# A change to a kernel

A Trainium2 kernel in raw Bass. Each change is traced through the code before it is run; then its result is given, and at the end why.

## The inputs

From the reference program:

~~~python
kernel_name = 'mk_conv_attn_hybrid_d2_conv_nchw256_r4_12e807'
~~~

The reference program's inputs, by name, type and shape:

~~~text
x: float32 [4, 64, 16, 16]
L0_conv_w1: float32 [16, 64]
L0_conv_gamma: float32 [16]
L0_conv_beta: float32 [16]
L0_conv_mean: float32 [16]
L0_conv_var: float32 [16]
L0_conv_w2: float32 [196, 16]
L0_conv_b2: float32 [196]
L0_conv_wp: float32 [64, 64]
L1_attn_Wq: float32 [64, 512]
L1_attn_Wk: float32 [64, 512]
L1_attn_Wv: float32 [64, 512]
L1_attn_Wo: float32 [512, 64]
L1_ffn_Wr: float32 [64, 8]
L1_ffn_br: float32 [8]
L1_ffn_W1: float32 [8, 64, 128]
L1_ffn_b1: float32 [8, 128]
L1_ffn_W2: float32 [8, 128, 64]
L1_ffn_b2: float32 [8, 64]
L1_ffn_gamma: float32 [64]
L1_ffn_beta: float32 [64]
~~~

## The kernel

This version passes the check below. Parts that the changes do not touch are left out, as marked.

~~~python
from contextlib import ExitStack
import concourse.bass as bass
from concourse import mybir
F32 = mybir.dt.float32
BF16 = mybir.dt.bfloat16
U32 = mybir.dt.uint32
ALU = mybir.AluOpType
ACT = mybir.ActivationFunctionType
AX = mybir.AxisListType
P = 128
B, C, H, W = 4, 64, 16, 16
HW = H * W
BH = B // 2
TOK = P
NS = HW // TOK
NT = BH * NS * 2
NQ = BH * NS
K = 7
PAD = K // 2
GC = 16
G = C // GC
CR = C // 4
QUAD = 32
GPAIR = QUAD // GC
HP = H // 2
WINR = K + 1
TAP0 = 2 * W - 1
TAPS = TAP0 + P + 1
EDGES = [*range(PAD), *range(W - PAD, W)]
YBLK = 4
WB = W // YBLK
YROWS = [(1, 1), (1, 2), (1, 3), None, (2, 1), (2, 2), (3, 1)]
PART1, PART2, PART3 = slice(0, 4 * CR), slice(4 * CR, 6 * CR), slice(6 * CR, 7 * CR)
BIAS0 = 7 * CR
GRP = C // 2
HEADS = 8
EXP = 8
FF = 128
TOPK = 2
CAPACITY = -(-B * HW * 5 // (4 * EXP))
EPS = 1e-5
BANK = 512
NBANK = 8
F_BN, F_MASK, F_W1, F_PICK = 0, 4, 6, 6 + 2 * CR
F_GROUP = F_PICK + 4 * CR
F_END = F_GROUP + P
C_ID, C_BLK, C_MEAN = 0, P, 2 * P
C_ROW = C_MEAN + 1
C_HALF = C_ROW + C
C_SIGN = C_HALF + B
C_OFFS = C_SIGN + B * TOPK
C_END = C_OFFS + B * TOPK
HH = HEADS // 2
VC = C + 1
WARM = {"start": 7, "stats": 2, "bands": 1, "norm1": 3, "gram": 1, "scores": 1,
        "deviations": 4, "softmax": 1, "values": 1, "m": 2, "output": 2, "norm2": 1,
        "logits": 2, "loads": 3, "scaled": 2, "two_best": 3, "choice": 2, "expert": 1, "sample": 2, "norm3": 5}
CHUNKS = [
    ("gn0", "V"), ("gn1", "V"), ("y", "A"), ("x0", "A"), ("x1", "A"), ("x2", "A"), ("ys0", "V"), ("ys1", "V"), ("ys2", "V"), ("ys3", "V"), ("x3", "A"),
    ("w0", "V"), ("w1", "V"), ("w2", "A"), ("w3", "A"), ("w4", "V"), ("w5", "A"), ("w6", "V"), ("w7", "A"),
    ("t0", "O"), ("t1", "O"), ("t2", "O"), ("t3", "O"), ("d0", "V"), ("d1", "V"), ("d2", "V"), ("d3", "V"),
    ("gram", "V"), ("eT", "A"), ("gq0", "V"), ("gq1", "A"), ("gm", "V"), ("attn0", "V"), ("attn1", "V"), ("rows", "A"), ("avar", "A"),
    ("o0", "O"), ("o1", "O"), ("v00", "V"), ("v01", "V"), ("v10", "V"), ("v11", "V"), ("m", "V"), ("o2", "O"), ("o3", "O"),
    ("t2T", "A"), ("fsum", "V"), ("fT", "A"), ("logits", "V"), ("loads", "V"),
    ("h0", "A"), ("h1", "A"), ("h2", "A"), ("h3", "A"), ("gates", "V"), ("h4", "A"), ("h5", "A"),
    ("h6", "A"), ("h7", "A"), ("ffn0", "V"), ("ffn1", "V"), ("ffn2", "V"), ("ffn3", "V"), ("nT0", "V"), ("nT1", "V"),
]
INDEX = {name: j for j, (name, _) in enumerate(CHUNKS)}
FIRST = [(t, k, l) for t in range(BH) for l in range(2) for k in range(TOPK)]
E_ACT = [("product", 0), ("product", 1), ("read", 0), ("root", 0), ("product", 2), ("read", 1), ("apply", 0), ("root", 1),
         ("product", 3), ("read", 2), ("apply", 1), ("root", 2), ("read", 3), ("apply", 2), ("root", 3), ("apply", 3)]
E_DVE = [("product", 0), ("product", 1), ("stats", 0), ("moments", 0), ("product", 2), ("invert", 0), ("shift", 0), ("stats", 1),
         ("apply", 0), ("moments", 1), ("product", 3), ("invert", 1), ("shift", 1), ("stats", 2), ("apply", 1), ("moments", 2),
         ("invert", 2), ("shift", 2), ("stats", 3), ("apply", 2), ("moments", 3), ("invert", 3), ("shift", 3), ("apply", 3)]
def reads_until(j):
    return sum(1 for _, r in CHUNKS[:j + 1] if r == CHUNKS[j][1])
def build(nc, d, out):
    with ExitStack() as ctx:
        def sb(name, shape, dt=F32):
            return ctx.enter_context(nc.sbuf_tensor(name, shape, dt))
        def sem(name):
            return ctx.enter_context(nc.semaphore(name))
        consts = sb("consts", [P, C_END])
        ident = consts[:, C_ID:C_ID + P]
        blk = consts[:, C_BLK:C_BLK + P]
# ... lines 86 to 88 left out
        w1d = front[:, F_W1:F_W1 + 2 * CR]
        ypick = front[:, F_PICK:F_PICK + 4 * CR].bitcast(BF16).rearrange("p (l r) -> p l r", l=2)
        group = front[:, F_GROUP:F_GROUP + P]
        meanw = consts[:, C_MEAN:C_MEAN + 1]
        half_of = consts[:, C_HALF:C_HALF + B]
        sign_of = consts[0:B, C_SIGN:C_SIGN + B * TOPK]
        offs_of = consts[0:B, C_OFFS:C_OFFS + B * TOPK]
# ... lines 96 to 98 left out
        zeros = sb("zeros", [P, BANK], BF16)
        bn_t = sb("bn_t", [P, 7])
        w2r = sb("w2r", [P, G * K * K])
        w2a = sb("w2a", [P, G * K * K], BF16)
        w2d = sb("w2d", [P, G * K * K])
        w2b = sb("w2b", [P, G * K * K], BF16)
        w2c = sb("w2c", [P, G, K, K], BF16)
        wpg = sb("wpg", [P, GPAIR, 2, C])
        wq = sb("wq", [P, HEADS * C])
        wk = sb("wk", [P, HEADS, 2, C])
        wvT = sb("wvT", [P, HEADS, VC])
# ... lines 110 to 127 left out
        yc = sb("yc", [P, W, 2, 2, BH * HP], BF16)
        xw = sb("xw", [P, BH, HP, P])
        wt = sb("wt", [P, 2, BH, HP, 2, G, W])
        dsb = sb("dsb", [P, GPAIR, BH, H, W])
        t = sb("t", [P, NT, C])
        e = sb("e", [P, NT, C])
        eT = sb("eT", [P, BH, HW])
        gram = sb("gram", [P, BH, P])
        gq = sb("gq", [P, BH, HEADS, C])
        ac = sb("ac", [P, HEADS, BH, C])
        asq = sb("asq", [P, HEADS, BH, C])
        gm = sb("gm", [P, BH, HEADS, 2])
# ... lines 140 to 146 left out
        wks = sb("wks", [P, HEADS, 2])
        wkm = sb("wkm", [P, HEADS, 2])
# ... lines 149 to 174 left out
        norms = {k: (sb(k + "_st", [P, NT, 6]), sb(k + "_mv", [P, NT, 2]), sb(k + "_sd", [P, NT]), sb(k + "_nb", [P, NQ])) for k in "efn"}
        ps = ctx.enter_context(nc.psum_tensor("ps", [P, NBANK, BANK], F32))
        def bank(name):
            return ps[:, INDEX[name] % NBANK, :]
        written = sem("psum_written")
        read_v = sem("psum_read_by_vector")
        read_a = sem("psum_read_by_scalar")
        read_o = sem("psum_sums_read_by_scalar")
        v_seq = sem("vector_steps")
        dma = {k: sem("loaded_" + k) for k in ("const", "x", "xg", "front", "w2", "wp", "wq", "wk", "wv", "wo", "wr", "w_ffn", "fb1", "fb2", "gb", "br")}
        stored = sem("stored")
        const = {k: sem("made_" + k) for k in ("wk", "wks", "taps", "gram", "m", "xp", "ones", "eps", "zeros", "bias_rows")}
        made = {k: sem("done_" + k) for k in (
            "taps", "e", "wqs", "wks", "wqm", "wkm", "wqc", "wkc", "prob", "f", "gate", "w1s", "w2s", "b2s", "n", "bn_std", "e_g", "e_nb", "attn_in", "f_g", "n_g",
            "e_rs", "f_rs", "n_rs", "f_nb", "n_nb", "attn_out", "e_var", "e_std", "f_var", "f_std", "n_var", "n_std", "result",
            "tap_parts", "score_deviations_inverted", "row_sums_inverted", "residual_bias", "values_weighted", "group_variances", "group_deviations", "products_read_by_scalar",
            "gram_read_by_scalar", "scores_squared", "score_deviations", "m_read_by_scalar",
            "exp_first", "row_sum_inverted", "scaled_first_softmax", "two_best", "exp_second", "gate_difference", "gate_tanh",
            "gate_rows", "choice", "channel_moments",
            "bn_scale_shift", "reduction_parts", "w2_first", "w2_rest", "w2_second", "group_scales", "score_sums")}
        block = ctx.enter_context(nc.Block())
        def wait_chunk(eng, name):
            eng.wait_ge(written, INDEX[name] + 1)
        def wait_read(eng, name):
            j = INDEX[name]
            eng.wait_ge({"V": read_v, "A": read_a, "O": read_o}[CHUNKS[j][1]], reads_until(j))
        def involution_reads(eng, copy, names, read):
            for name in names:
                wait_chunk(eng, name)
                src = bank(name)
                i = int(name[1:])
                if name[0] == "x":
                    t_, q = divmod(4 * i, HP)
                    copy(xw[:, t_, q:q + 4, :], src).then_inc(read, 1)
                else:
                    g, w0 = i % G, 8 * (i // G)
                    copy(wt[:, :, :, :, :, g, w0:w0 + 8].rearrange("p l t q r w -> p (l t q) r w"),
                         src.rearrange("p (w r q) -> p q r w", w=8, r=2)).then_inc(read, 1)
        def read_product(eng, copy, i, quads, done):
            t_, s = divmod(i, NS)
            wait_chunk(eng, f"d{i}")
            for q in quads:
                r = slice(q * QUAD, (q + 1) * QUAD)
                g = q * GPAIR % G
                ins = copy(dsb[r, :, t_, 8 * s:8 * s + 8, :].rearrange("p g h w -> p h g w"),
                           bank(f"d{i}")[r, :].rearrange("p (h g w) -> p h g w", h=8, g=G)[:, :, g:g + GPAIR, :])
            ins.then_inc(done, 1)
        def choice(eng, b):
            return nc.values_load_multi_w_load_instructions(
                pick[b:b + 1, :], engines=[eng.engine], min_val=0, max_val=EXP - 1,
                skip_runtime_bounds_check_because="pick keeps the low three bits only, so it is below EXP")[1]
        def edge_taps(copy, v, done):
            w = EDGES[v - 1]
            lo, hi = max(0, PAD - w), min(K, W + PAD - w)
            at = TAP0 - PAD
            dst = taps[:, :, v, at:at + K * W].rearrange("p g (i j) -> p g i j", j=W)[:, :, :, lo:hi]
            copy(dst, w2c[:, :, :, lo:hi]).then_inc(done, 1)
        def high_half(ap):
            return ap.bitcast(BF16).rearrange("p (n two) -> p n two", two=2)[:, :, 1]
        @block.sync
        def _(sp):
            sp.dma_start(front[:, :], d["front"]).then_inc(dma["front"], 16)
            sp.dma_start(w2r[:, :], d["w2r"]).then_inc(dma["w2"], 16)
            sp.dma_start(x[:, :, :], d["x"].rearrange("(t u) c h w -> (u c) t (h w)", t=BH)).then_inc(dma["x"], 16)
            sp.dma_start(wpg[:, :, :, :], d["wpg"]).then_inc(dma["wp"], 16)
            for l in range(2):
                sp.dma_start(wq[l * C:(l + 1) * C, :], d["L1_attn_Wq"]).then_inc(dma["wq"], 16)
            sp.wait_ge(const["wk"], 1)
            for l in range(2):
                sp.dma_start(wk[l * C:(l + 1) * C, :, l, :], d["L1_attn_Wk"].rearrange("c (h e) -> c h e", h=HEADS)).then_inc(dma["wk"], 16)
            sp.dma_start(wvT[:, :, :], d["wvT"]).then_inc(dma["wv"], 16)
            sp.dma_start(fb1T[:, :], d["b1T"]).then_inc(dma["fb1"], 16)
            sp.dma_start(wo[:, :, :], d["wo"]).then_inc(dma["wo"], 16)
            for l in range(2):
                sp.dma_start(gb[l * C:(l + 1) * C, 0:1], d["L1_ffn_gamma"].rearrange("(c o) -> c o", o=1)).then_inc(dma["gb"], 16)
                sp.dma_start(gb[l * C:(l + 1) * C, 1:2], d["L1_ffn_beta"].rearrange("(c o) -> c o", o=1)).then_inc(dma["gb"], 16)
            for l in range(2):
# ... lines 252 to 258 left out
        def _(pool):
            def zero(ap, name):
                return pool.memset(ap, 0.0).then_inc(const[name], 1)
# ... lines 262 to 275 left out
            zero(m[:, :, :, :], "m")
            pool.wait_ge(made["wks"], 2)
            pool.tensor_scalar(wkm[:, :, :], wks[:, :, :], 1.0 / C, None, ALU.mult).then_inc(made["wkm"], 1)
            pool.wait_ge(made["wkm"], 1)
            for l in range(2):
                half = slice(l * C, (l + 1) * C)
                pool.tensor_tensor(wk[half, :, l, :], wk[half, :, l, :], wkm[half, :, l].unsqueeze(2).to_broadcast([C, HEADS, C]), ALU.subtract).then_inc(made["wkc"], 1)
            pool.wait_ge(made["wkc"], 2)
            pool.wait_ge(made["wqs"], 1)
            pool.tensor_scalar(wqm[:, :], wqs[:, :], 1.0 / C, None, ALU.mult).then_inc(made["wqm"], 1)
            pool.wait_ge(made["wqm"], 1)
            pool.tensor_tensor(wqc[:, :].rearrange("p (h d) -> p h d", h=HEADS), wq[:, :].rearrange("p (h d) -> p h d", h=HEADS),
                               wqm[:, :].unsqueeze(2).to_broadcast([P, HEADS, C]), ALU.subtract).then_inc(made["wqc"], 1)
            pool.wait_ge(made["f"], NQ)
            pool.wait_ge(made["f_g"], NQ)
            for i in range(BH):
                pool.wait_ge(made["b2s"], i + 1)
                pool.tensor_tensor(fb[:, 4 * i:4 * i + 4, :].rearrange("p (s l) c -> p s (l c)", s=NS), f[:, 4 * i:4 * i + 4, :].rearrange("p (s l) c -> p s (l c)", s=NS),
                                   b2s[:, 2 * i:2 * i + 2, :].rearrange("p l c -> p (l c)").unsqueeze(1).to_broadcast([P, NS, P]), ALU.add).then_inc(made["residual_bias"], 1)
        @block.scalar
        def _(act):
            act.dma_start(xg[:, :], d["x"].rearrange("b (g r) h w -> (b g) (r h w)", r=2)).then_inc(dma["xg"], 16)
            act.dma_start(consts[:, :], d["consts"]).then_inc(dma["const"], 16)
            act.preload_act_table(ACT.Sqrt)
            def copy(dst, src):
                return act.activation(dst, src, ACT.Copy)
            def root(k, i):
                _, mv, sd, _ = norms[k]
                act.wait_ge(made[k + "_var"], i + 1)
                act.activation(sd[:, 2 * i:2 * i + 2], mv[:, 2 * i:2 * i + 2, 1], ACT.Sqrt, bias=eps[:, :]).then_inc(made[k + "_std"], 1)
            def apply(k, dst, src, i):
                _, _, sd, nb = norms[k]
                j = 2 * i + 1
                act.wait_ge(made[k + "_nb"], i + 1)
                act.activation(dst[:, j, :], src[:, j, :], ACT.Identity, scale=sd[:, j:j + 1], bias=nb[:, i:i + 1]).then_inc(made[k + "_g"], 1)
            def read_input(i):
                act.wait_ge(made["attn_in"], i + 1)
                copy(t[:, 2 * i:2 * i + 2, :], bank(f"t{i}")[:, 0:P]).then_inc(read_o, 1)
            def read_output(i):
                act.wait_ge(made["attn_out"], i + 1)
                copy(t2[:, 2 * i:2 * i + 2, :], bank(f"o{i}")[:, 0:P]).then_inc(read_o, 1)
            act.wait_ge(const["eps"], 1)
            act.wait_ge(dma["front"], 16)
            act.activation(bn_t[:, 0:1], bnv[:, 3:4], ACT.Sqrt, bias=eps[:, :]).then_inc(made["bn_std"], 1)
            act.wait_ge(made["channel_moments"], 1)
            act.activation(gd[:, 0:1], gmv[:, 1:2], ACT.Sqrt, bias=eps[:, :]).then_inc(made["group_deviations"], 1)
            act.wait_ge(dma["w2"], 16)
            copy(w2a[:, :], w2r[:, :]).then_inc(made["w2_first"], 1)
            act.wait_ge(made["w2_rest"], 1)
            copy(w2b[:, :], w2d[:, :]).then_inc(made["w2_second"], 1)
            act.wait_ge(made["bn_scale_shift"], 1)
            wait_chunk(act, "y")
            act.activation(yf[:, :, :, :], bank("y").rearrange("p (o v) -> p o v", v=P)[:, 0, :].rearrange("p (q r w) -> p w r q", r=2, w=WB), ACT.Relu,
                           bias=bn_t[:, 5:6], scale=bn_t[:, 6:7]).then_inc(read_a, 1)
            act.wait_ge(made["tap_parts"], 1)
            act.wait_ge(const["taps"], 2)
            for v in (3, 4, 6):
                edge_taps(copy, v, made["taps"])
            involution_reads(act, copy, [c for c, r in CHUNKS[INDEX["x0"]:INDEX["w7"] + 1] if r == "A"], read_a)
            for step, i in E_ACT:
                if step == "product":
                    read_product(act, copy, i, (2, 3), made["products_read_by_scalar"])
                elif step == "read":
                    read_input(i)
                elif step == "root":
                    root("e", i)
                else:
                    apply("e", e, t, i)
            act.wait_ge(const["gram"], 1)
            wait_chunk(act, "gram")
            copy(gram[C:, :, C:], bank("gram")[C:, 0:BH * P].rearrange("p (t q) -> p t q", t=BH)[:, :, C:]).then_inc(made["gram_read_by_scalar"], 1)
            wait_chunk(act, "eT")
            copy(eT[:, :, :], bank("eT")).then_inc(read_a, 1)
            wait_chunk(act, "gq1")
            copy(gq[:, :, HH:, :], bank("gq1").rearrange("p (t h e) -> p t h e", t=BH, h=HH)).then_inc(read_a, 1)
            for i in range(2):
                wait_chunk(act, f"attn{i}")
                act.activation(asq[:, HH * i:HH * (i + 1), :, :], bank(f"attn{i}"), ACT.Square).then_inc(made["scores_squared"], 1)
            wait_chunk(act, "rows")
            act.activation(rsq[:, :, :, :], bank("rows")[0:C, 0:HEADS * BH * 2], ACT.Square).then_inc(read_a, 1)
            wait_chunk(act, "avar")
            act.activation(asd[:, :, :], bank("avar")[:, 0:HEADS * BH], ACT.Sqrt, bias=eps[:, :]).then_inc(read_a, 1)
            act.preload_act_table(ACT.Exp)
            for i in range(2):
                wait_read(act, f"attn{i}")
                act.activation(prob[:, HH * i:HH * (i + 1), :, :], ac[:, HH * i:HH * (i + 1), :, :], ACT.Exp).then_inc(made["prob"], 1)
            act.preload_act_table(ACT.Sqrt)
            act.wait_ge(const["m"], 1)
            wait_chunk(act, "m")
            copy(m[C:, :, 1, :], bank("m")[C:, 0:BH * C].rearrange("p (t j) -> p t j", t=BH)).then_inc(made["m_read_by_scalar"], 1)
            for i in range(NQ):
                read_output(i)
# ... lines 368 to 409 left out
        def _(dve):
            steps = [0]
            def mark(ins):
                steps[0] += 1
                ins.then_inc(v_seq, 1)
            def after_mark():
                dve.wait_ge(v_seq, steps[0])
            def link(ins):
                mark(ins)
                after_mark()
            def newton(cases):
                for r, _, tmp in cases:
                    ins = dve.tensor_tensor(tmp, r, r, ALU.mult)
                link(ins)
                for _, v, tmp in cases:
                    ins = dve.scalar_tensor_tensor(tmp, tmp, -0.5, v, ALU.mult, ALU.mult)
                link(ins)
                for r, _, tmp in cases:
                    ins = dve.scalar_tensor_tensor(r, tmp, 1.5, r, ALU.add, ALU.mult)
                link(ins)
            counted = {}
            def stats(k, src, i):
                for j in (2 * i, 2 * i + 1):
                    ins = dve.bn_stats(norms[k][0][:, j, :], src[:, j, :])
                mark(ins)
                counted[k, i] = steps[0]
            def moments(k, i):
                st, mv, _, _ = norms[k]
                dve.wait_ge(v_seq, counted[k, i])
                dve.bn_aggr(mv[:, 2 * i, :], st[:, 2 * i, :])
                dve.bn_aggr(mv[:, 2 * i + 1, :], st[:, 2 * i + 1, :]).then_inc(made[k + "_var"], 1)
            def invert(k, i):
                sd = norms[k][2][:, 2 * i:2 * i + 2]
                dve.wait_ge(made[k + "_std"], i + 1)
                dve.reciprocal(sd, sd).then_inc(made[k + "_rs"], 1)
            def shift(k, i):
                _, mv, sd, nb = norms[k]
                j = 2 * i + 1
                dve.wait_ge(made[k + "_var"], i + 1)
                dve.wait_ge(made[k + "_rs"], i + 1)
                dve.scalar_tensor_tensor(nb[:, i:i + 1], mv[:, j, 0:1], -1.0, sd[:, j:j + 1], ALU.mult, ALU.mult).then_inc(made[k + "_nb"], 1)
            def apply(k, dst, src, i, tiles=1):
                _, mv, sd, _ = norms[k]
                dve.wait_ge(made[k + "_var"], i + 1)
                dve.wait_ge(made[k + "_rs"], i + 1)
                for j in range(2 * i, 2 * i + tiles):
                    ins = dve.tensor_scalar(dst[:, j, :], src[:, j, :], mv[:, j, 0:1], sd[:, j:j + 1], ALU.subtract, ALU.mult)
                ins.then_inc(made[k], 1)
            def add_output(i):
                dve.wait_ge(made["residual_bias"], i // NS + 1)
                wait_chunk(dve, f"ffn{i}")
                dve.tensor_tensor(u[:, 2 * i:2 * i + 2, :].rearrange("p i c -> p (i c)"), bank(f"ffn{i}")[:, 0:P],
                                  fb[:, 2 * i:2 * i + 2, :].rearrange("p i c -> p (i c)"), ALU.add).then_inc(read_v, 1)
# ... lines 463 to 498 left out
            dve.scalar_tensor_tensor(w2c[:, :, :, :].rearrange("p g i j -> p (g i j)"), w2b[:, :], mask[:, 1:2], w2d[:, :], ALU.mult, ALU.add).then_inc(made["tap_parts"], 1)
# ... lines 500 to 514 left out
            involution_reads(dve, dve.tensor_copy, mine, read_v)
            dve.wait_ge(dma["wq"], 32)
            dve.wait_ge(dma["wk"], 32)
            dve.reduce_sum(wqs[:, :], wq[:, :].rearrange("p (h e) -> p h e", h=HEADS), AX.X).then_inc(made["wqs"], 1)
            dve.wait_ge(const["wks"], 1)
            for l in range(2):
                r = slice(l * C, (l + 1) * C)
                dve.reduce_sum(wks[r, :, l], wk[r, :, l, :], AX.X).then_inc(made["wks"], 1)
            for step, i in E_DVE:
                if step == "product":
                    read_product(dve, dve.tensor_copy, i, (0, 1), read_v)
                elif step == "stats":
                    wait_read(dve, f"t{i}")
                    stats("e", t, i)
                elif step == "moments":
                    moments("e", i)
                elif step == "invert":
                    invert("e", i)
                elif step == "shift":
                    shift("e", i)
                else:
                    apply("e", e, t, i)
            dve.wait_ge(const["gram"], 1)
            wait_chunk(dve, "gram")
            gr_ps = bank("gram")[:, 0:BH * P].rearrange("p (t q) -> p t q", t=BH)
            dve.tensor_copy(gram[0:C, :, 0:C], gr_ps[0:C, :, 0:C]).then_inc(read_v, 1)
            wait_chunk(dve, "gq0")
            dve.tensor_copy(gq[:, :, 0:HH, :], bank("gq0").rearrange("p (t h e) -> p t h e", t=BH, h=HH)).then_inc(read_v, 1)
            wait_chunk(dve, "gm")
            dve.tensor_copy(gm[:, :, :, :], bank("gm")[:, 0:BH * HEADS * 2].rearrange("p (t h l) -> p t h l", t=BH, l=2)).then_inc(read_v, 1)
            for i in range(2):
                dve.wait_ge(made["scores_squared"], i + 1)
# ... lines 547 to 621 left out
            def result(i):
                wait_read(dve, "t2T")
                dve.wait_ge(dma["gb"], 64)
                wait_chunk(dve, f"nT{i}")
                dve.scalar_tensor_tensor(res[:, i, :], bank(f"nT{i}")[:, 0:HW], gb[:, 0:1], t2T[:, i, :], ALU.mult, ALU.add).then_inc(made["result"], 1)
# ... lines 627 to 641 left out
        def _(pe):
            def begin(name):
                j = INDEX[name]
                if j >= NBANK:
                    wait_read(pe, CHUNKS[j - NBANK][0])
                return bank(name)
            def mm(dst, lhsT, rhs, start=True, stop=True):
                return pe.matmul(dst, lhsT, rhs, start=start, stop=stop)
            def keep_warm(name, n):
                dst = begin(name)
                for _ in range(n):
                    mm(dst, zeros[:, 0:P], zeros[:, :])
# ... lines 654 to 672 left out
            def windows(i):
                dst = begin(f"x{i}")
                for j in range(4):
                    t_, q = divmod(4 * i + j, HP)
                    ins = pe.transpose(dst[:, j * P:(j + 1) * P], xp[:, t_, 2 * q:2 * q + WINR, :], ident)
                ins.then_inc(written, 1)
            def spread(src, rows, done=False):
                for j in range(YBLK):
                    blk_ = slice(2 * CR * j, 2 * CR * (j + 1))
                    for l in range(2):
                        ins = mm(bank(f"ys{j}")[rows, 0:HW].rearrange("p (v o l q) -> p v o l q", v=WB, o=2, l=2)[:, :, :, l, :],
                                 ypick[blk_, l, 0:rows.stop - rows.start], high_half(src[blk_, :]).rearrange("p (v o q) -> p v o q", v=WB, o=2))
                    if done:
                        ins.then_inc(written, 1)
# ... lines 687 to 714 left out
            for i in range(NQ):
                t_, s = divmod(i, NS)
                mm(begin(f"t{i}")[:, 0:P], x[:, t_, s * TOK:(s + 1) * TOK], ident, True, False).then_inc(written, 1)
            wait_read(pe, "w6")
            wait_read(pe, "w7")
            def group_product(i):
                t_, s = divmod(i, NS)
                dst = begin(f"d{i}")
                for j in range(4):
                    q = 4 * s + j
                    for l in range(2):
                        ins = mm(dst[l * C:(l + 1) * C, j * P:(j + 1) * P], xw[:, t_, q, l * C:(l + 1) * C], wt[:, l, t_, q, :, :, :])
                ins.then_inc(written, 1)
            def project(i):
                t_, s = divmod(i, NS)
                wait_read(pe, f"d{i}")
                pe.wait_ge(made["products_read_by_scalar"], i + 1)
                for g in range(GPAIR):
                    ins = mm(bank(f"t{i}")[:, 0:P], dsb[:, g, t_, 8 * s:8 * s + 8, :], wpg[:, g, :, :], False, g == GPAIR - 1)
                ins.then_inc(made["attn_in"], 1)
            group_product(0)
            pe.wait_ge(dma["wp"], 16)
            for i in range(1, NQ):
                group_product(i)
                project(i - 1)
            project(NQ - 1)
            gram_, eT_ = begin("gram"), begin("eT")
            for i in range(NQ):
                t_, s = divmod(i, NS)
                pe.wait_ge(made["e"], i + 1)
                pe.wait_ge(made["e_g"], i + 1)
                last = mm(gram_[:, t_ * P:(t_ + 1) * P], e[:, 2 * i:2 * i + 2, :], e[:, 2 * i:2 * i + 2, :], s == 0, s == NS - 1)
                if i == NQ - 1:
                    last.then_inc(written, 1)
                ins = pe.transpose(eT_[:, i * P:(i + 1) * P], e[:, 2 * i:2 * i + 2, :], ident)
                if i == NQ - 1:
                    ins.then_inc(written, 1)
                if 0 < i < NQ - 1:
                    keep_warm("gq0", WARM["norm1"])
            keep_warm("gq0", WARM["gram"])
            pe.wait_ge(dma["wq"], 32)
            wait_read(pe, "gram")
            pe.wait_ge(made["gram_read_by_scalar"], 1)
            for i in range(2):
                dst = begin(f"gq{i}")
                for t_ in range(BH):
                    ins = mm(dst[:, t_ * HH * C:(t_ + 1) * HH * C], gram[:, t_, :], wq[:, i * HH * C:(i + 1) * HH * C])
                ins.then_inc(written, 1)
            dst = begin("gm")
            pe.wait_ge(made["wks"], 2)
            pe.wait_ge(made["wkm"], 1)
            for t_ in range(BH):
                ins = mm(dst[:, t_ * HEADS * 2:(t_ + 1) * HEADS * 2], gram[:, t_, :], wkm[:, :, :])
            ins.then_inc(written, 1)
            pe.wait_ge(made["wkc"], 2)
            for i in range(2):
                wait_read(pe, f"gq{i}")
                dst = begin(f"attn{i}")
                for q in range(HH):
                    hd = i * HH + q
                    ins = mm(dst[:, q * P:(q + 1) * P], wk[:, hd, :, :], gq[:, :, hd, :])
                ins.then_inc(written, 1)
            dst = begin("rows")
            pe.wait_ge(made["wqc"], 1)
# ... lines 779 to 789 left out
            pe.wait_ge(made["score_sums"], 2)
            mm(dst[:, 0:HEADS * BH], blk, ast[:, :, :], False, True).then_inc(written, 1)
            wait_read(pe, "t3")
            wait_read(pe, "avar")
            mm(begin("o0")[:, 0:P], ident, t[:, 0:2, :], True, False).then_inc(written, 1)
            keep_warm("o1", WARM["deviations"])
            wait_read(pe, "attn0")
            mm(begin("o1")[:, 0:P], ident, t[:, 2:4, :], True, False).then_inc(written, 1)
            keep_warm("v00", WARM["softmax"])
            pe.wait_ge(dma["wv"], 16)
            for i in range(2):
                pe.wait_ge(made["prob"], i + 1)
# ... lines 802 to 892 left out
            for i in range(BH):
                dst = begin(f"nT{i}")
                for s in range(NS):
# ... lines 896 to 898 left out
                    ins = pe.transpose(dst[:, s * P:(s + 1) * P], n[:, 2 * j:2 * j + 2, :], ident)
                ins.then_inc(written, 1)
NAMES = ["x", "L1_attn_Wq", "L1_attn_Wk", "L1_ffn_Wr", "L1_ffn_br", "L1_ffn_W1",
         "L1_ffn_W2", "L1_ffn_b2", "L1_ffn_gamma", "L1_ffn_beta"]
def shape_constants(np):
    c = np.zeros((P, C_END), np.float32)
    p = np.arange(P)
    c[:, C_ID:C_ID + P] = np.eye(P)
    c[:, C_BLK:C_BLK + P] = (p[:, None] // C == p[None, :] // C) / (C * C)
    c[:, C_MEAN] = 1.0 / HW
    c[:, C_HALF:C_HALF + B] = p[:, None] // C == np.arange(B)[None, :] % 2
    for b in range(B):
        c[b, C_SIGN + TOPK * b:C_SIGN + TOPK * (b + 1)] = [0.5, -0.5]
        c[b, C_OFFS + TOPK * b:C_OFFS + TOPK * (b + 1)] = 0.5
    c[0:C, C_ROW:C_ROW + C] = 1.0 / C
    return c
def front_layout(np, w1, gamma, beta, mean, var, w2, b2, wp):
    f = np.zeros((P, F_END), np.float32)
    for i, v in enumerate((gamma, beta, mean, var)):
        f[:, F_BN + i] = np.tile(v, 2 * YBLK)
    w2r = np.zeros((P, G * K * K), np.float32)
    for j, row in enumerate(YROWS):
        if row is not None:
            r = slice(CR * j, CR * (j + 1))
            w2r[r] = w2.T
            f[r, F_MASK:F_MASK + 2] = [-(row[1] > 1), -(row[1] > 2)]
    for i in range(3):
        w2r[BIAS0 + i] = b2
        f[BIAS0 + i, F_MASK:F_MASK + 2] = [-(i > 0), -(i > 1)]
    pick = np.zeros((P, 2, 4 * CR), np.uint16)
    for l in range(2):
        f[l * C:(l + 1) * C, F_W1 + l * CR:F_W1 + (l + 1) * CR] = w1.T
        for j in range(YBLK):
            for k in range(3):
                pick[np.arange(CR) + (2 * j + l) * CR, l, np.arange(CR) + CR * k] = 0x3F80
    f[:, F_PICK:F_PICK + 4 * CR] = pick.reshape(P, 8 * CR).view(np.float32)
    p = np.arange(P)
    f[:, F_GROUP:F_GROUP + P] = (p[:, None] % C == (p // C * GRP + p % C // 2)[None, :]) * -0.5
    wpg = np.zeros((2, GPAIR, GC * 2, GPAIR, 2, C), np.float32)
    for l in range(2):
        for half in range(2):
            for g in range(GPAIR):
                wpg[l, half, GC * g:GC * (g + 1), g, l, :] = wp[:, QUAD * half + GC * g:QUAD * half + GC * (g + 1)].T
    return f, w2r, wpg.reshape(P, GPAIR, 2, C)
def kernel(**inputs):
    import numpy as np
    import concourse.bacc as bacc
    from concourse.bass_utils import run_bass_kernel_spmd
    nc = bacc.Bacc("TRN2", target_bir_lowering=False, num_devices=1)
    packed = {k: np.asarray(v) for k, v in inputs.items()}
    arrays = {"in_" + k: np.ascontiguousarray(packed[k]) for k in NAMES}
    arrays["in_front"], arrays["in_w2r"], arrays["in_wpg"] = front_layout(np, *(packed["L0_conv_" + k] for k in ("w1", "gamma", "beta", "mean", "var", "w2", "b2", "wp")))
    wvT = np.ones((2, C, HEADS, VC), np.float32)
    wvT[:, :, :, 0:C] = packed["L1_attn_Wv"].T.reshape(HEADS, C, C).transpose(1, 0, 2)
    arrays["in_wvT"] = wvT.reshape(P, HEADS, VC)
    arrays["in_wo"] = np.ascontiguousarray(packed["L1_attn_Wo"].reshape(C, HH, 2, C).transpose(2, 0, 1, 3).reshape(P, HH, C))
    arrays["in_b1T"] = np.ascontiguousarray(packed["L1_ffn_b1"].T)
    arrays["in_consts"] = shape_constants(np)
    dram = {k[3:]: nc.dram_tensor(k, v.shape, F32, kind="ExternalInput").ap() for k, v in arrays.items()}
    out = nc.dram_tensor("out", (B, C, H, W), F32, kind="ExternalOutput").ap()
    build(nc, dram, out)
    r = run_bass_kernel_spmd(nc, [arrays], core_ids=[0])
    return r.results[0]["out"]
~~~

## The check

Each version is built for the chip and then run in the instruction-level simulator with its race detector on. The run must end, and the outputs must be finite and agree with the reference within bounds. A version can fail by a data race, a semaphore race, a deadlock, NaN or inf, wrong values, a read of memory that it has not written, or a refusal by the build. The simulator fills memory that was never written with NaN and refuses most reads of bytes that still belong to an earlier tile. The race detector takes semaphore waits and drains, with what follows from them, as order. Queue order serves between TensorE's matmuls and transposes, except in the row-tile case below; on another engine it does not order a compute instruction's write after an earlier compute instruction's read, whatever the distance. It also counts as data races, when nothing orders them, two engines on one PSUM bank and 32-partition quadrant, reads included; two matmuls from different row tiles of one tiling mode into one bank and quadrant; and two Pool instructions in which different Q7 cores both read or both write the same 16 partitions, the cores being counted from each operand's start partition. A wait on an engine's compute instruction covers its earlier compute instructions. Most reads of SBUF or PSUM bytes last written under another tensor's name are refused, padding included.

## Change 1, to the kernel above

~~~diff
--- before.py
+++ after.py
@@ -49,29 +49,25 @@
 C_HALF = C_ROW + C
 C_SIGN = C_HALF + B
 C_OFFS = C_SIGN + B * TOPK
-C_END = C_OFFS + B * TOPK
+C_PART = C_OFFS + B * TOPK
+C_END = C_PART + GPAIR
 HH = HEADS // 2
 VC = C + 1
-WARM = {"start": 7, "stats": 2, "bands": 1, "norm1": 3, "gram": 1, "scores": 1,
+WARM = {"start": 7, "stats": 2, "bands": 1, "norm1": 2, "gram": 1, "scores": 1,
         "deviations": 4, "softmax": 1, "values": 1, "m": 2, "output": 2, "norm2": 1,
         "logits": 2, "loads": 3, "scaled": 2, "two_best": 3, "choice": 2, "expert": 1, "sample": 2, "norm3": 5}
 CHUNKS = [
     ("gn0", "V"), ("gn1", "V"), ("y", "A"), ("x0", "A"), ("x1", "A"), ("x2", "A"), ("ys0", "V"), ("ys1", "V"), ("ys2", "V"), ("ys3", "V"), ("x3", "A"),
     ("w0", "V"), ("w1", "V"), ("w2", "A"), ("w3", "A"), ("w4", "V"), ("w5", "A"), ("w6", "V"), ("w7", "A"),
     ("t0", "O"), ("t1", "O"), ("t2", "O"), ("t3", "O"), ("d0", "V"), ("d1", "V"), ("d2", "V"), ("d3", "V"),
-    ("gram", "V"), ("eT", "A"), ("gq0", "V"), ("gq1", "A"), ("gm", "V"), ("attn0", "V"), ("attn1", "V"), ("rows", "A"), ("avar", "A"),
-    ("o0", "O"), ("o1", "O"), ("v00", "V"), ("v01", "V"), ("v10", "V"), ("v11", "V"), ("m", "V"), ("o2", "O"), ("o3", "O"),
+    ("wqz", "A"), ("wkz", "V"), ("gram", "V"), ("gq0", "V"), ("gq1", "A"), ("gm", "V"), ("attn0", "V"), ("attn1", "V"), ("rows", "A"), ("avar", "A"),
+    ("o0", "O"), ("o1", "O"), ("eT", "A"), ("v00", "V"), ("v01", "V"), ("v10", "V"), ("v11", "V"), ("m", "V"), ("o2", "O"), ("o3", "O"),
     ("t2T", "A"), ("fsum", "V"), ("fT", "A"), ("logits", "V"), ("loads", "V"),
     ("h0", "A"), ("h1", "A"), ("h2", "A"), ("h3", "A"), ("gates", "V"), ("h4", "A"), ("h5", "A"),
     ("h6", "A"), ("h7", "A"), ("ffn0", "V"), ("ffn1", "V"), ("ffn2", "V"), ("ffn3", "V"), ("nT0", "V"), ("nT1", "V"),
 ]
 INDEX = {name: j for j, (name, _) in enumerate(CHUNKS)}
 FIRST = [(t, k, l) for t in range(BH) for l in range(2) for k in range(TOPK)]
-E_ACT = [("product", 0), ("product", 1), ("read", 0), ("root", 0), ("product", 2), ("read", 1), ("apply", 0), ("root", 1),
-         ("product", 3), ("read", 2), ("apply", 1), ("root", 2), ("read", 3), ("apply", 2), ("root", 3), ("apply", 3)]
-E_DVE = [("product", 0), ("product", 1), ("stats", 0), ("moments", 0), ("product", 2), ("invert", 0), ("shift", 0), ("stats", 1),
-         ("apply", 0), ("moments", 1), ("product", 3), ("invert", 1), ("shift", 1), ("stats", 2), ("apply", 1), ("moments", 2),
-         ("invert", 2), ("shift", 2), ("stats", 3), ("apply", 2), ("moments", 3), ("invert", 3), ("shift", 3), ("apply", 3)]
 def reads_until(j):
     return sum(1 for _, r in CHUNKS[:j + 1] if r == CHUNKS[j][1])
 def build(nc, d, out):
@@ -89,6 +85,7 @@
         w1d = front[:, F_W1:F_W1 + 2 * CR]
         ypick = front[:, F_PICK:F_PICK + 4 * CR].bitcast(BF16).rearrange("p (l r) -> p l r", l=2)
         group = front[:, F_GROUP:F_GROUP + P]
+        part_of = consts[:, C_PART:C_PART + GPAIR]
         meanw = consts[:, C_MEAN:C_MEAN + 1]
         half_of = consts[:, C_HALF:C_HALF + B]
         sign_of = consts[0:B, C_SIGN:C_SIGN + B * TOPK]
@@ -103,7 +100,7 @@
         w2d = sb("w2d", [P, G * K * K])
         w2b = sb("w2b", [P, G * K * K], BF16)
         w2c = sb("w2c", [P, G, K, K], BF16)
-        wpg = sb("wpg", [P, GPAIR, 2, C])
+        wpb = sb("wpb", [P, 2, C])
         wq = sb("wq", [P, HEADS * C])
         wk = sb("wk", [P, HEADS, 2, C])
         wvT = sb("wvT", [P, HEADS, VC])
@@ -128,8 +125,15 @@
         yc = sb("yc", [P, W, 2, 2, BH * HP], BF16)
         xw = sb("xw", [P, BH, HP, P])
         wt = sb("wt", [P, 2, BH, HP, 2, G, W])
-        dsb = sb("dsb", [P, GPAIR, BH, H, W])
+        dhalf = sb("dhalf", [P, NQ, P])
+        dsb = sb("dsb", [P, NQ, P])
         t = sb("t", [P, NT, C])
+        ts = sb("ts", [P, NT, C])
+        ev = sb("ev", [P, NT])
+        evr = sb("evr", [P, NT])
+        cen = sb("cen", [P, P])
+        wqz = sb("wqz", [P, HEADS * C])
+        wkz = sb("wkz", [P, HEADS, 2])
         e = sb("e", [P, NT, C])
         eT = sb("eT", [P, BH, HW])
         gram = sb("gram", [P, BH, P])
@@ -187,7 +191,7 @@
         made = {k: sem("done_" + k) for k in (
             "taps", "e", "wqs", "wks", "wqm", "wkm", "wqc", "wkc", "prob", "f", "gate", "w1s", "w2s", "b2s", "n", "bn_std", "e_g", "e_nb", "attn_in", "f_g", "n_g",
             "e_rs", "f_rs", "n_rs", "f_nb", "n_nb", "attn_out", "e_var", "e_std", "f_var", "f_std", "n_var", "n_std", "result",
-            "tap_parts", "score_deviations_inverted", "row_sums_inverted", "residual_bias", "values_weighted", "group_variances", "group_deviations", "products_read_by_scalar",
+            "tap_parts", "score_deviations_inverted", "row_sums_inverted", "residual_bias", "values_weighted", "group_variances", "group_deviations", "half_products", "input_stats", "centring", "input_variances", "input_roots", "scaled_inputs", "scaled_inputs_g", "e_inverse",
             "gram_read_by_scalar", "scores_squared", "score_deviations", "m_read_by_scalar",
             "exp_first", "row_sum_inverted", "scaled_first_softmax", "two_best", "exp_second", "gate_difference", "gate_tanh",
             "gate_rows", "choice", "channel_moments",
@@ -210,15 +214,8 @@
                     g, w0 = i % G, 8 * (i // G)
                     copy(wt[:, :, :, :, :, g, w0:w0 + 8].rearrange("p l t q r w -> p (l t q) r w"),
                          src.rearrange("p (w r q) -> p q r w", w=8, r=2)).then_inc(read, 1)
-        def read_product(eng, copy, i, quads, done):
-            t_, s = divmod(i, NS)
-            wait_chunk(eng, f"d{i}")
-            for q in quads:
-                r = slice(q * QUAD, (q + 1) * QUAD)
-                g = q * GPAIR % G
-                ins = copy(dsb[r, :, t_, 8 * s:8 * s + 8, :].rearrange("p g h w -> p h g w"),
-                           bank(f"d{i}")[r, :].rearrange("p (h g w) -> p h g w", h=8, g=G)[:, :, g:g + GPAIR, :])
-            ins.then_inc(done, 1)
+        def product_half(i, g):
+            return bank(f"d{i}")[:, 0:2 * P].rearrange("p (h g w) -> p g h w", h=8, g=GPAIR)[:, g, :, :]
         def choice(eng, b):
             return nc.values_load_multi_w_load_instructions(
                 pick[b:b + 1, :], engines=[eng.engine], min_val=0, max_val=EXP - 1,
@@ -236,7 +233,7 @@
             sp.dma_start(front[:, :], d["front"]).then_inc(dma["front"], 16)
             sp.dma_start(w2r[:, :], d["w2r"]).then_inc(dma["w2"], 16)
             sp.dma_start(x[:, :, :], d["x"].rearrange("(t u) c h w -> (u c) t (h w)", t=BH)).then_inc(dma["x"], 16)
-            sp.dma_start(wpg[:, :, :, :], d["wpg"]).then_inc(dma["wp"], 16)
+            sp.dma_start(wpb[:, :, :], d["wpb"]).then_inc(dma["wp"], 16)
             for l in range(2):
                 sp.dma_start(wq[l * C:(l + 1) * C, :], d["L1_attn_Wq"]).then_inc(dma["wq"], 16)
             sp.wait_ge(const["wk"], 1)
@@ -283,9 +280,22 @@
             pool.wait_ge(made["wkc"], 2)
             pool.wait_ge(made["wqs"], 1)
             pool.tensor_scalar(wqm[:, :], wqs[:, :], 1.0 / C, None, ALU.mult).then_inc(made["wqm"], 1)
+            pool.wait_ge(dma["const"], 16)
+            pool.tensor_scalar(cen[:, :], blk, -float(C), None, ALU.mult).then_inc(made["centring"], 1)
+            pool.wait_ge(made["centring"], 1)
+            pool.tensor_tensor(cen[:, :], cen[:, :], ident, ALU.add).then_inc(made["centring"], 1)
             pool.wait_ge(made["wqm"], 1)
             pool.tensor_tensor(wqc[:, :].rearrange("p (h d) -> p h d", h=HEADS), wq[:, :].rearrange("p (h d) -> p h d", h=HEADS),
                                wqm[:, :].unsqueeze(2).to_broadcast([P, HEADS, C]), ALU.subtract).then_inc(made["wqc"], 1)
+            for i in range(NQ):
+                wait_read(pool, f"t{i}")
+                pool.wait_ge(made["e_inverse"], i + 1)
+                j = 2 * i + 1
+                pool.tensor_scalar(ts[:, j, :], t[:, j, :], norms["e"][1][:, j, 0:1], evr[:, j:j + 1], ALU.subtract, ALU.mult).then_inc(made["scaled_inputs_g"], 1)
+            pool.wait_ge(made["scaled_inputs"], NQ)
+            pool.wait_ge(made["scaled_inputs_g"], NQ)
+            pool.wait_ge(made["input_roots"], 1)
+            pool.tensor_tensor(e[:, :, :], ts[:, :, :], norms["e"][2][:, :].unsqueeze(2).to_broadcast([P, NT, C]), ALU.mult).then_inc(made["e"], 1)
             pool.wait_ge(made["f"], NQ)
             pool.wait_ge(made["f_g"], NQ)
             for i in range(BH):
@@ -309,7 +319,7 @@
                 act.wait_ge(made[k + "_nb"], i + 1)
                 act.activation(dst[:, j, :], src[:, j, :], ACT.Identity, scale=sd[:, j:j + 1], bias=nb[:, i:i + 1]).then_inc(made[k + "_g"], 1)
             def read_input(i):
-                act.wait_ge(made["attn_in"], i + 1)
+                act.wait_ge(made["input_stats"], i + 1)
                 copy(t[:, 2 * i:2 * i + 2, :], bank(f"t{i}")[:, 0:P]).then_inc(read_o, 1)
             def read_output(i):
                 act.wait_ge(made["attn_out"], i + 1)
@@ -332,20 +342,25 @@
             for v in (3, 4, 6):
                 edge_taps(copy, v, made["taps"])
             involution_reads(act, copy, [c for c, r in CHUNKS[INDEX["x0"]:INDEX["w7"] + 1] if r == "A"], read_a)
-            for step, i in E_ACT:
-                if step == "product":
-                    read_product(act, copy, i, (2, 3), made["products_read_by_scalar"])
-                elif step == "read":
-                    read_input(i)
-                elif step == "root":
-                    root("e", i)
-                else:
-                    apply("e", e, t, i)
+            def first_half(i):
+                act.wait_ge(dma["const"], 16)
+                wait_chunk(act, f"d{i}")
+                act.activation(dhalf[:, i, :].rearrange("p (h w) -> p h w", h=8), product_half(i, 0), ACT.Copy, scale=part_of[:, 0:1]).then_inc(made["half_products"], 1)
+            first_half(0)
+            first_half(1)
+            read_input(0)
+            first_half(2)
+            read_input(1)
+            first_half(3)
+            read_input(2)
+            read_input(3)
+            wait_chunk(act, "wqz")
+            copy(wqz[:, :], bank("wqz")).then_inc(read_a, 1)
             act.wait_ge(const["gram"], 1)
             wait_chunk(act, "gram")
             copy(gram[C:, :, C:], bank("gram")[C:, 0:BH * P].rearrange("p (t q) -> p t q", t=BH)[:, :, C:]).then_inc(made["gram_read_by_scalar"], 1)
-            wait_chunk(act, "eT")
-            copy(eT[:, :, :], bank("eT")).then_inc(read_a, 1)
+            act.wait_ge(made["input_variances"], NQ)
+            act.activation(norms["e"][2][:, :], ev[:, :], ACT.Sqrt).then_inc(made["input_roots"], 1)
             wait_chunk(act, "gq1")
             copy(gq[:, :, HH:, :], bank("gq1").rearrange("p (t h e) -> p t h e", t=BH, h=HH)).then_inc(read_a, 1)
             for i in range(2):
@@ -360,6 +375,8 @@
                 wait_read(act, f"attn{i}")
                 act.activation(prob[:, HH * i:HH * (i + 1), :, :], ac[:, HH * i:HH * (i + 1), :, :], ACT.Exp).then_inc(made["prob"], 1)
             act.preload_act_table(ACT.Sqrt)
+            wait_chunk(act, "eT")
+            copy(eT[:, :, :], bank("eT")).then_inc(read_a, 1)
             act.wait_ge(const["m"], 1)
             wait_chunk(act, "m")
             copy(m[C:, :, 1, :], bank("m")[C:, 0:BH * C].rearrange("p (t j) -> p t j", t=BH)).then_inc(made["m_read_by_scalar"], 1)
@@ -520,20 +537,57 @@
             for l in range(2):
                 r = slice(l * C, (l + 1) * C)
                 dve.reduce_sum(wks[r, :, l], wk[r, :, l, :], AX.X).then_inc(made["wks"], 1)
-            for step, i in E_DVE:
-                if step == "product":
-                    read_product(dve, dve.tensor_copy, i, (0, 1), read_v)
-                elif step == "stats":
-                    wait_read(dve, f"t{i}")
-                    stats("e", t, i)
-                elif step == "moments":
-                    moments("e", i)
-                elif step == "invert":
-                    invert("e", i)
-                elif step == "shift":
-                    shift("e", i)
-                else:
-                    apply("e", e, t, i)
+            def second_half(i):
+                dve.wait_ge(made["half_products"], i + 1)
+                dve.scalar_tensor_tensor(dsb[:, i, :].rearrange("p (h w) -> p h w", h=8), product_half(i, 1), part_of[:, 1:2],
+                                         dhalf[:, i, :].rearrange("p (h w) -> p h w", h=8), ALU.mult, ALU.add).then_inc(read_v, 1)
+            def input_stats(i):
+                dve.wait_ge(made["attn_in"], i + 1)
+                for j in (2 * i, 2 * i + 1):
+                    ins = dve.bn_stats(norms["e"][0][:, j, :], bank(f"t{i}")[:, (j - 2 * i) * C:(j - 2 * i + 1) * C])
+                ins.then_inc(made["input_stats"], 1)
+            def input_moments(i):
+                st, mv, _, _ = norms["e"]
+                dve.wait_ge(made["input_stats"], i + 1)
+                dve.bn_aggr(mv[:, 2 * i, :], st[:, 2 * i, :])
+                dve.bn_aggr(mv[:, 2 * i + 1, :], st[:, 2 * i + 1, :]).then_inc(made["e_var"], 1)
+            def input_variance(i):
+                dve.wait_ge(made["e_var"], i + 1)
+                dve.tensor_scalar(ev[:, 2 * i:2 * i + 2], norms["e"][1][:, 2 * i:2 * i + 2, 1], EPS, None, ALU.add).then_inc(made["input_variances"], 1)
+            def input_inverse(i):
+                dve.wait_ge(made["input_variances"], i + 1)
+                dve.reciprocal(evr[:, 2 * i:2 * i + 2], ev[:, 2 * i:2 * i + 2]).then_inc(made["e_inverse"], 1)
+            def input_scale(i):
+                j = 2 * i
+                wait_read(dve, f"t{i}")
+                dve.wait_ge(made["e_inverse"], i + 1)
+                dve.tensor_scalar(ts[:, j, :], t[:, j, :], norms["e"][1][:, j, 0:1], evr[:, j:j + 1], ALU.subtract, ALU.mult).then_inc(made["scaled_inputs"], 1)
+            second_half(0)
+            second_half(1)
+            input_stats(0)
+            second_half(2)
+            input_moments(0)
+            input_stats(1)
+            input_variance(0)
+            second_half(3)
+            input_inverse(0)
+            input_moments(1)
+            input_stats(2)
+            input_scale(0)
+            input_variance(1)
+            input_moments(2)
+            input_inverse(1)
+            input_stats(3)
+            input_variance(2)
+            input_moments(3)
+            input_inverse(2)
+            input_variance(3)
+            input_scale(1)
+            input_inverse(3)
+            input_scale(2)
+            input_scale(3)
+            wait_chunk(dve, "wkz")
+            dve.tensor_copy(wkz[:, :, :], bank("wkz")[:, 0:HEADS * 2].rearrange("p (h l) -> p h l", l=2)).then_inc(read_v, 1)
             dve.wait_ge(const["gram"], 1)
             wait_chunk(dve, "gram")
             gr_ps = bank("gram")[:, 0:BH * P].rearrange("p (t q) -> p t q", t=BH)
@@ -722,15 +776,14 @@
                 dst = begin(f"d{i}")
                 for j in range(4):
                     q = 4 * s + j
-                    for l in range(2):
-                        ins = mm(dst[l * C:(l + 1) * C, j * P:(j + 1) * P], xw[:, t_, q, l * C:(l + 1) * C], wt[:, l, t_, q, :, :, :])
+                    for quad in range(P // QUAD):
+                        l, g = divmod(quad * GPAIR, G)
+                        r = slice(quad * QUAD, (quad + 1) * QUAD)
+                        ins = mm(dst[r, j * C:(j + 1) * C], xw[:, t_, q, r], wt[:, l, t_, q, :, g:g + GPAIR, :])
                 ins.then_inc(written, 1)
             def project(i):
-                t_, s = divmod(i, NS)
                 wait_read(pe, f"d{i}")
-                pe.wait_ge(made["products_read_by_scalar"], i + 1)
-                for g in range(GPAIR):
-                    ins = mm(bank(f"t{i}")[:, 0:P], dsb[:, g, t_, 8 * s:8 * s + 8, :], wpg[:, g, :, :], False, g == GPAIR - 1)
+                ins = mm(bank(f"t{i}")[:, 0:P], dsb[:, i, :], wpb[:, :, :], False, True)
                 ins.then_inc(made["attn_in"], 1)
             group_product(0)
             pe.wait_ge(dma["wp"], 16)
@@ -738,33 +791,36 @@
                 group_product(i)
                 project(i - 1)
             project(NQ - 1)
-            gram_, eT_ = begin("gram"), begin("eT")
+            pe.wait_ge(dma["wq"], 32)
+            pe.wait_ge(made["centring"], 2)
+            mm(begin("wqz"), cen[:, :], wq[:, :]).then_inc(written, 1)
+            pe.wait_ge(made["wks"], 2)
+            pe.wait_ge(made["wkm"], 1)
+            mm(begin("wkz")[:, 0:HEADS * 2], cen[:, :], wkm[:, :, :]).then_inc(written, 1)
+            dst = begin("gram")
             for i in range(NQ):
                 t_, s = divmod(i, NS)
-                pe.wait_ge(made["e"], i + 1)
-                pe.wait_ge(made["e_g"], i + 1)
-                last = mm(gram_[:, t_ * P:(t_ + 1) * P], e[:, 2 * i:2 * i + 2, :], e[:, 2 * i:2 * i + 2, :], s == 0, s == NS - 1)
-                if i == NQ - 1:
-                    last.then_inc(written, 1)
-                ins = pe.transpose(eT_[:, i * P:(i + 1) * P], e[:, 2 * i:2 * i + 2, :], ident)
+                wait_read(pe, f"t{i}")
+                pe.wait_ge(made["scaled_inputs"], i + 1)
+                pe.wait_ge(made["scaled_inputs_g"], i + 1)
+                ins = mm(dst[:, t_ * P:(t_ + 1) * P], t[:, 2 * i:2 * i + 2, :], ts[:, 2 * i:2 * i + 2, :], s == 0, s == NS - 1)
                 if i == NQ - 1:
                     ins.then_inc(written, 1)
                 if 0 < i < NQ - 1:
                     keep_warm("gq0", WARM["norm1"])
             keep_warm("gq0", WARM["gram"])
-            pe.wait_ge(dma["wq"], 32)
+            wait_read(pe, "wqz")
             wait_read(pe, "gram")
             pe.wait_ge(made["gram_read_by_scalar"], 1)
             for i in range(2):
                 dst = begin(f"gq{i}")
                 for t_ in range(BH):
-                    ins = mm(dst[:, t_ * HH * C:(t_ + 1) * HH * C], gram[:, t_, :], wq[:, i * HH * C:(i + 1) * HH * C])
+                    ins = mm(dst[:, t_ * HH * C:(t_ + 1) * HH * C], gram[:, t_, :], wqz[:, i * HH * C:(i + 1) * HH * C])
                 ins.then_inc(written, 1)
             dst = begin("gm")
-            pe.wait_ge(made["wks"], 2)
-            pe.wait_ge(made["wkm"], 1)
+            wait_read(pe, "wkz")
             for t_ in range(BH):
-                ins = mm(dst[:, t_ * HEADS * 2:(t_ + 1) * HEADS * 2], gram[:, t_, :], wkm[:, :, :])
+                ins = mm(dst[:, t_ * HEADS * 2:(t_ + 1) * HEADS * 2], gram[:, t_, :], wkz[:, :, :])
             ins.then_inc(written, 1)
             pe.wait_ge(made["wkc"], 2)
             for i in range(2):
@@ -795,7 +851,11 @@
             keep_warm("o1", WARM["deviations"])
             wait_read(pe, "attn0")
             mm(begin("o1")[:, 0:P], ident, t[:, 2:4, :], True, False).then_inc(written, 1)
-            keep_warm("v00", WARM["softmax"])
+            dst = begin("eT")
+            pe.wait_ge(made["e"], 1)
+            for i in range(NQ):
+                ins = pe.transpose(dst[:, i * P:(i + 1) * P], e[:, 2 * i:2 * i + 2, :], ident)
+            ins.then_inc(written, 1)
             pe.wait_ge(dma["wv"], 16)
             for i in range(2):
                 pe.wait_ge(made["prob"], i + 1)
@@ -906,6 +966,7 @@
     c[:, C_ID:C_ID + P] = np.eye(P)
     c[:, C_BLK:C_BLK + P] = (p[:, None] // C == p[None, :] // C) / (C * C)
     c[:, C_MEAN] = 1.0 / HW
+    c[:, C_PART:C_PART + GPAIR] = (p[:, None] % QUAD) // GC == np.arange(GPAIR)[None, :]
     c[:, C_HALF:C_HALF + B] = p[:, None] // C == np.arange(B)[None, :] % 2
     for b in range(B):
         c[b, C_SIGN + TOPK * b:C_SIGN + TOPK * (b + 1)] = [0.5, -0.5]
@@ -934,12 +995,10 @@
     f[:, F_PICK:F_PICK + 4 * CR] = pick.reshape(P, 8 * CR).view(np.float32)
     p = np.arange(P)
     f[:, F_GROUP:F_GROUP + P] = (p[:, None] % C == (p // C * GRP + p % C // 2)[None, :]) * -0.5
-    wpg = np.zeros((2, GPAIR, GC * 2, GPAIR, 2, C), np.float32)
+    wpb = np.zeros((2, C, 2, C), np.float32)
     for l in range(2):
-        for half in range(2):
-            for g in range(GPAIR):
-                wpg[l, half, GC * g:GC * (g + 1), g, l, :] = wp[:, QUAD * half + GC * g:QUAD * half + GC * (g + 1)].T
-    return f, w2r, wpg.reshape(P, GPAIR, 2, C)
+        wpb[l, :, l, :] = wp.T
+    return f, w2r, wpb.reshape(P, 2, C)
 def kernel(**inputs):
     import numpy as np
     import concourse.bacc as bacc
@@ -947,7 +1006,7 @@
     nc = bacc.Bacc("TRN2", target_bir_lowering=False, num_devices=1)
     packed = {k: np.asarray(v) for k, v in inputs.items()}
     arrays = {"in_" + k: np.ascontiguousarray(packed[k]) for k in NAMES}
-    arrays["in_front"], arrays["in_w2r"], arrays["in_wpg"] = front_layout(np, *(packed["L0_conv_" + k] for k in ("w1", "gamma", "beta", "mean", "var", "w2", "b2", "wp")))
+    arrays["in_front"], arrays["in_w2r"], arrays["in_wpb"] = front_layout(np, *(packed["L0_conv_" + k] for k in ("w1", "gamma", "beta", "mean", "var", "w2", "b2", "wp")))
     wvT = np.ones((2, C, HEADS, VC), np.float32)
     wvT[:, :, :, 0:C] = packed["L1_attn_Wv"].T.reshape(HEADS, C, C).transpose(1, 0, 2)
     arrays["in_wvT"] = wvT.reshape(P, HEADS, VC)
~~~

### Trace

**Step 1. The hunks in order.**
- Constants: `C_PART` adds 2 columns and `norm1` drops 3→2. `CHUNKS` gains `wqz`, `wkz`, and moves `eT` from before `gq0` to between `o1` and `v00`. `E_ACT` and `E_DVE` go.
- Buffers: `wpg`→`wpb`. `dhalf`, `ts`, `ev`, `evr`, `cen`, `wqz`, `wkz` are new and `dsb` is reshaped.
- Semaphores: `products_read_by_scalar` is removed; `half_products`, `input_stats`, `centring`, `input_variances`, `input_roots`, `scaled_inputs`, `scaled_inputs_g`, `e_inverse` are added.
- `read_product` becomes `product_half`.
- Pool: `cen`, the odd tiles of `ts`, and all of `e`.
- ACT: first halves, input reads, the `wqz` copy, one root, a later `eT` copy.
- DVE: second halves, statistics from PSUM, inverses, even tiles of `ts`, the `wkz` copy.
- PE: product by quadrants, one projection, `wqz`/`wkz`, gram from `t` and `ts`, late transposes of `e`.
- Host: `part_of` and `wpb`.

**Step 2. Indices and banks.** New: t0..t3 = 19..22 (banks 3..6), d0..d3 = 23..26 (7,0,1,2), wqz 27 (3), wkz 28 (4), gram 29 (5), gq0 30 (6), gq1 31 (7), gm 32 (0), attn0 33 (1), attn1 34 (2), rows 35 (3), avar 36 (4), o0 37 (5), o1 38 (6), eT 39 (7), v00 40 (0), v01 41, v10 42, v11 43 (3), m 44 (4), o2 45 (5), o3 46 (6), t2T 47 (7). The visible PE increments of `written` follow this order. `read_v` goes d0..d3, wkz, gram, gq0, gm. `read_a` goes wqz, gq1, rows, avar, eT. Both match the list.

**Step 3. Product by quadrants.** quad 0 gives l=0, g=0; quad 1 l=0, g=2; quad 3 l=1, g=2. Each lhsT is [128, 32], each rhs 2·2·16 = 64 columns, and the output is `dst[r, j*C:(j+1)*C]`. Contraction covers 128 partitions, so these are column tiles, not different row tiles. Column j·64 + r·32 + g·16 + w is h = 2j+r under `"p (h g w) -> p g h w"`, using 256 columns. Repeated starts in a quadrant clear bits of finished products only, and bits, not data, are cleared (the Trainium skill, PSUM page). Values are safe.

**Step 4. Selecting halves.** ACT writes `dhalf` = half 0 × `part_of[:,0]`; DVE waits `half_products` i+1, then adds half 1 × `part_of[:,1]`. For p=16, (16%32)//16 = 1, the second group, as required. DVE has one PSUM input and SBUF for the rest. The two engines do not share the bank at once because of that wait, and DVE's `read_v` also carries the ACT read to PE. Consts are covered by ACT's `dma["const"]` wait and then by the chain. `wpb[l, :, l, :] = wp.T` matches partition l·64+c.

**Step 5. Can the interleave block?** ACT: halves 0, 1, read 0, half 2, read 1, half 3. Read 0 needs `input_stats` 1; DVE issues it after second half 1 and needs `attn_in` 1, i.e. project 0, which follows group_product(1). Second half 2 follows stats 0, so no cycle arises. Middle: read 1 needs stats 1, which precedes second half 3. Last: stats 3 needs project(3), needing only d3. Moments, variance and inverse each wait on their predecessor and count 1 to 4 in order.

**Step 6. Does bank reuse respect the DVE reads of t?** ACT's `read_input` waits `input_stats`, incremented on the second `bn_stats`, and only then increments `read_o`. wqz waits t0, wkz t1, gram t2, gq0 warmups t3. Both readers are covered.

**Step 7. Pool.** `cen` = I − C·blk, where blk holds 1/C², hence centring per half; the second instruction waits `centring` 1. `ts` waits the t read and `e_inverse`. `e` waits both scaling counts and `input_roots`. All start at partition 0, and the earlier partition-64 instructions are fenced by `wkc` 2. Operands are in SBUF.

**Step 8. Algebra.** With v = var+eps, Σ t_c(t_c'−m)/v = Σ e_c e_c' + r_c'. PE computes gramᵀ·wqz, so the extra term is r_c' times a column sum of wqz, which is zero. G·1 = 0, thus G·wqz = G·wq. The same holds for wkz. `e` = ts·√v is the former e. The halves off the diagonal still come from the zeroed `gram`.

**Step 9. eT moved.** Formerly `begin("o0")`, 36, waited for eT, 28. That implicit wait is gone. ACT now copies `eT` before its m copy, which increments `m_read_by_scalar`; a wait on that increment covers the eT copy. PE's use of eT and m lies in left-out lines. `begin("eT")` waits gq1, and `made["e"]` depends on nothing later in PE.

**Step 10. Other predecessors that changed.** v00 now waits gm, v11 rows, m avar: all read before those points by the printed ACT and DVE flow. t2T now waits eT. The distance that differs in kind is o0 to o2. Before, o2 was 43 and `begin("o2")` waited for avar, 35, long finished; o3, 44, waited for o0. Now o2, 45, waits for o0, 37, and o3 for o1.

**Step 11. What does a wait on o0 need?** `reads_until` for o0 is 5 on `read_o`, given by `read_output(0)`, which waits `attn_out` 1. ACT reaches it only after copying m. So PE must have finished the first output projection before any `begin("o2")`. The PE lines from m to the outputs are left out. The printed pattern fills idle time with a `keep_warm` on the next chunk: `keep_warm("gq0", WARM["gram"])` after gram, `keep_warm("o1", WARM["deviations"])` after o0, and formerly v00 after o1. `WARM` has an entry `"m": 2`. After m, the next chunk is o2, and in the passing code o3 could not have served, because it waited for o0. If that fill or an o2 seed stands before the first output, PE waits for ACT's read of o0, ACT for `attn_out`, and `attn_out` for PE.

**Step 12. Space and the ACT operand.** Growth is about 4 KiB, and the full total cannot be formed. A per-partition scale on `ACT.Copy` matches the scale operand the Trainium skill (ScalarE page) describes; it gives no restriction for Copy.

**Step 13. Weighing.** Printed arithmetic, reads and orders hold. For a pass, the riskiest new access is PE's use of the late eT, closed through the m copy's increment. The one dangerous change is the new predecessor of o2; its deciding line is not printed, but the `WARM["m"]` entry and the fill convention point to a begin before the first output. The forecast is a hang there, with a pass as the real alternative.

Verdict before the run: it deadlocks (chance of passing: 44 in 100).

### Result

The version passed the check. It also gave the right result on a Trainium2 chip.

## Why change 1 passed

A near version failed with a data race:

~~~text
PsumBankConflict: PSUM bank conflict (core 0): Activation READ(ps) and the earlier DVE READ(ps) both use PSUM bank 3, partitions 0-31, and nothing orders them: the earlier instruction is DVE instruction #40 and engine Activation is only synchronized with DVE instructions through #37.
Prior Instruction I-416 : DVE BNStats out=[dt.float32@e_st_set+6:[[48, 128], [1, 6]]] in=[dt.float32@ps_set+1600:[[4096, 128], [1, 64]]]  update:S[vector_steps]++1
Current Instruction I-175 : ACT Activation wait:S[done_attn_in]>=1 out=[dt.float32@t_set:[[512, 128], [1, 128]]] in=[dt.float32@ps_set+1536:[[4096, 128], [1, 128]], 0, 1, 0] func=ActivationFunctionType.Copy  update:S[psum_sums_read_by_scalar]++1
~~~

From that version to this one:

~~~diff
--- before.py
+++ after.py
@@ -192,5 +192,5 @@
             "taps", "e", "wqs", "wks", "wqm", "wkm", "wqc", "wkc", "prob", "f", "gate", "w1s", "w2s", "b2s", "n", "bn_std", "e_g", "e_nb", "attn_in", "f_g", "n_g",
             "e_rs", "f_rs", "n_rs", "f_nb", "n_nb", "attn_out", "e_var", "e_std", "f_var", "f_std", "n_var", "n_std", "result",
-            "tap_parts", "score_deviations_inverted", "row_sums_inverted", "residual_bias", "values_weighted", "group_variances", "group_deviations", "half_products", "centring", "input_variances", "input_roots", "scaled_inputs", "scaled_inputs_g", "e_inverse",
+            "tap_parts", "score_deviations_inverted", "row_sums_inverted", "residual_bias", "values_weighted", "group_variances", "group_deviations", "half_products", "input_stats", "centring", "input_variances", "input_roots", "scaled_inputs", "scaled_inputs_g", "e_inverse",
             "gram_read_by_scalar", "scores_squared", "score_deviations", "m_read_by_scalar",
             "exp_first", "row_sum_inverted", "scaled_first_softmax", "two_best", "exp_second", "gate_difference", "gate_tanh",
@@ -320,5 +320,5 @@
                 act.activation(dst[:, j, :], src[:, j, :], ACT.Identity, scale=sd[:, j:j + 1], bias=nb[:, i:i + 1]).then_inc(made[k + "_g"], 1)
             def read_input(i):
-                act.wait_ge(made["attn_in"], i + 1)
+                act.wait_ge(made["input_stats"], i + 1)
                 copy(t[:, 2 * i:2 * i + 2, :], bank(f"t{i}")[:, 0:P]).then_inc(read_o, 1)
             def read_output(i):
@@ -546,6 +546,10 @@
                 for j in (2 * i, 2 * i + 1):
                     ins = dve.bn_stats(norms["e"][0][:, j, :], bank(f"t{i}")[:, (j - 2 * i) * C:(j - 2 * i + 1) * C])
-                mark(ins)
-                counted["e", i] = steps[0]
+                ins.then_inc(made["input_stats"], 1)
+            def input_moments(i):
+                st, mv, _, _ = norms["e"]
+                dve.wait_ge(made["input_stats"], i + 1)
+                dve.bn_aggr(mv[:, 2 * i, :], st[:, 2 * i, :])
+                dve.bn_aggr(mv[:, 2 * i + 1, :], st[:, 2 * i + 1, :]).then_inc(made["e_var"], 1)
             def input_variance(i):
                 dve.wait_ge(made["e_var"], i + 1)
@@ -556,24 +560,25 @@
             def input_scale(i):
                 j = 2 * i
+                wait_read(dve, f"t{i}")
                 dve.wait_ge(made["e_inverse"], i + 1)
-                dve.tensor_scalar(ts[:, j, :], bank(f"t{i}")[:, 0:C], norms["e"][1][:, j, 0:1], evr[:, j:j + 1], ALU.subtract, ALU.mult).then_inc(made["scaled_inputs"], 1)
+                dve.tensor_scalar(ts[:, j, :], t[:, j, :], norms["e"][1][:, j, 0:1], evr[:, j:j + 1], ALU.subtract, ALU.mult).then_inc(made["scaled_inputs"], 1)
             second_half(0)
             second_half(1)
             input_stats(0)
             second_half(2)
-            moments("e", 0)
+            input_moments(0)
             input_stats(1)
             input_variance(0)
             second_half(3)
             input_inverse(0)
-            moments("e", 1)
+            input_moments(1)
             input_stats(2)
             input_scale(0)
             input_variance(1)
-            moments("e", 2)
+            input_moments(2)
             input_inverse(1)
             input_stats(3)
             input_variance(2)
-            moments("e", 3)
+            input_moments(3)
             input_inverse(2)
             input_variance(3)
~~~

The easiest place to break was each `t{i}` bank, which DVE and ACT both read. `input_stats(i)` runs `dve.bn_stats` on `bank(f"t{i}")`, and `read_input(i)` copies the same bank into `t`.

In the near version ACT waited only on `made["attn_in"]`, the same projection signal that releases DVE. The message names the pair in bank 3 (t0, 19 mod 8): the ACT Copy at `ps_set+1536` waits `done_attn_in>=1`. The DVE BNStats at `ps_set+1600` increments only `vector_steps`, and ACT is synchronized with DVE only through #37 while the read is #40.

Here `ins.then_inc(made["input_stats"], 1)` sits on the second `bn_stats`, and ACT has `act.wait_ge(made["input_stats"], i + 1)`. By the check's rule, that wait also covers the first `bn_stats`.

The near version's `input_scale` read the bank again. It now has `wait_read(dve, f"t{i}")` and reads `t[:, j, :]` in SBUF; a conflict from the old read is likely but not run. `read_o` follows both bank readers, so PE's reuse of banks 3 to 6 is ordered after them.

The deciding rule, one PSUM bank and quadrant not used by two engines unordered, reads included, is in the message, the check and the PSUM page. That page reports an error and mostly wrong data for such reads on a chip.

The trace in hindsight. Step 13 went wrong. It turned step 11's "If that fill or an o2 seed stands before the first output" into the finding of a hang, resting on the entry `"m": 2` in `WARM` and a habit of filling with the next chunk. The arithmetic is right: o2 is 45, its predecessor is o0 at 37, and `reads_until` gives 5. But a cycle also needs a `begin("o2")` before PE signals the first `attn_out`, and no printed line has one. The printed seeds are only `begin("o0")` and `begin("o1")`, and a key in `WARM` names no target chunk. The evidence supported a new wait, not a cycle, and the run ended.

Step 13 also closes a second point too early: it calls PE's use of the late `eT` closed through the m copy's increment. Step 9 had said only that a wait on that increment would cover the copy, and that PE's use lies in left-out lines; no PE wait for `m_read_by_scalar` is printed. Printed lines show only that ACT copies `eT` before `m`.

Step 6 did close the real risk for the statistics, though it did not name the bank conflict. No step followed DVE's `input_scale` to its `wait_read` and its SBUF source.

To carry over. When statistics move from an SBUF copy to the PSUM bank itself, check that the other engine's copy waits for the last of those reads, or those reads for the copy, and that the two do not wait only for the matmul that releases both. When chunks are reordered, a new predecessor wait is a deadlock only once every edge of the cycle is shown.
